# Head reordered so that both k halves precede q, staging rooms in probs swapped, and the k/q stacking semaphores split per head-in-group

A Trainium2 kernel in raw Bass, reviewed for correctness before it was run.

## The reference

~~~python
import numpy as np
import jax
import jax.numpy as jnp
def _softmax(x, axis=-1):
    return jax.nn.softmax(x, axis=axis)
def _gelu(x):
    return jax.nn.gelu(x, approximate=True)
def _silu(x):
    return jax.nn.silu(x)
def _sigmoid(x):
    return jax.nn.sigmoid(x)
def _layernorm(x, axis=-1, eps=1e-05):
    m = jnp.mean(x, axis=axis, keepdims=True)
    v = jnp.var(x, axis=axis, keepdims=True)
    return (x - m) / jnp.sqrt(v + eps)
def _scatter_add(tgt, idx, src, axis=0):
    return tgt.at[idx].add(src)
def _segment_sum(src, seg, n):
    return jax.ops.segment_sum(src, seg, n)
kernel_name = 'mk_adj_preln_d1_adj_r2_b0ef6a'
def setup_inputs(seed: int=0):
    np.random.seed(seed)
    _w = jnp.asarray
    def _rec_inputs():
        import jax
        import jax.numpy as jnp
        _gk = jax.random.key(seed)
        x = 7.22e-05 + 1 * jax.random.normal(jax.random.fold_in(_gk, 1), (8, 1024, 512), jnp.float32)
        _a = jax.random.bernoulli(jax.random.fold_in(_gk, 2), 0.0078125, (8, 1024, 1024))
        _a = jnp.logical_or(_a, jnp.swapaxes(_a, -1, -2))
        _a = jnp.logical_or(_a, jnp.eye(1024, dtype=bool))
        _af = _a.astype(jnp.float32)
        _af = _af * jax.random.uniform(jax.random.fold_in(_gk, 3), (8, 1024, 1024), jnp.float32, 0.05, 4.42607)
        adj = _af
        return (x, adj)
    x, adj = _rec_inputs()
    def _L0_gnn_setup():
        import jax, jax.numpy as jnp
        import numpy as np
        NUM_HEADS = 16
        key = jax.random.key(seed)
        ks = jax.random.split(key, 7)
        B, N, D = (16, 256, 512)
        return {'x': jax.random.normal(ks[0], (B, N, D), dtype=jnp.float32), 'spatial_encoding': jax.random.normal(ks[1], (B, N, N), dtype=jnp.float32), 'edge_encoding': jax.random.normal(ks[2], (B, N, N), dtype=jnp.float32), 'Wq': jax.random.normal(ks[3], (D, D), dtype=jnp.float32) * D ** (-0.5), 'Wk': jax.random.normal(ks[4], (D, D), dtype=jnp.float32) * D ** (-0.5), 'Wv': jax.random.normal(ks[5], (D, D), dtype=jnp.float32) * D ** (-0.5), 'Wo': jax.random.normal(ks[6], (D, D), dtype=jnp.float32) * D ** (-0.5)}
    _L0_gnn_all = _L0_gnn_setup()
    _L0_gnn_in = {k: v for k, v in _L0_gnn_all.items() if k in ('Wq', 'Wk', 'Wv', 'Wo')}
    del _L0_gnn_all
    return {'x': x, 'adj': adj, 'L0_gnn_Wq': _L0_gnn_in['Wq'], 'L0_gnn_Wk': _L0_gnn_in['Wk'], 'L0_gnn_Wv': _L0_gnn_in['Wv'], 'L0_gnn_Wo': _L0_gnn_in['Wo']}
def reference(x, adj, L0_gnn_Wq, L0_gnn_Wk, L0_gnn_Wv, L0_gnn_Wo):
    import jax
    import jax.numpy as jnp
    def _L0_gnn_ref(x, spatial_encoding, edge_encoding, Wq, Wk, Wv, Wo):
        import jax, jax.numpy as jnp
        import numpy as np
        NUM_HEADS = 16
        B, N, D = x.shape
        H = NUM_HEADS
        hd = D // H
        scale = D ** (-0.5)
        def split_heads(t):
            return t.reshape(B, N, H, hd).transpose(0, 2, 1, 3)
        q = split_heads(x @ Wq.T)
        k = split_heads(x @ Wk.T)
        v = split_heads(x @ Wv.T)
        bias = (spatial_encoding + edge_encoding)[:, None]
        a = jnp.einsum('bhnd,bhmd->bhnm', q, k) * scale + bias
        row_nonzero = jnp.any(a != 0, axis=-1, keepdims=True)
        a = jnp.where(row_nonzero, a, -jnp.inf)
        p = jax.nn.softmax(a, axis=-1)
        p = jnp.where(jnp.isnan(p), 0.0, p)
        o = jnp.einsum('bhnm,bhmd->bhnd', p, v)
        o = o.transpose(0, 2, 1, 3).reshape(B, N, D)
        return o @ Wo.T
    h = jnp.maximum(_layernorm(x, axis=-1), 0.0)
    x = x + _L0_gnn_ref(h, adj, adj, L0_gnn_Wq, L0_gnn_Wk, L0_gnn_Wv, L0_gnn_Wo)
    return x
_drawn_inputs = setup_inputs
def setup_inputs(seed=0):
    import zlib
    import numpy as np
    out = dict(_drawn_inputs(seed))
    spreads = {}
    factors = {'L0_gnn_Wq': 3.005, 'L0_gnn_Wk': 2.957}
    for name, (base, spread) in spreads.items():
        noise = np.random.default_rng([zlib.crc32(name.encode()), seed]).standard_normal(out[name].shape)
        drawn = base * np.exp(spread * noise) if base else spread * noise
        out[name] = jnp.asarray(drawn.astype(out[name].dtype))
    for name, factor in factors.items():
        out[name] = (out[name] * factor).astype(out[name].dtype)
    return out
~~~

## The kernel before

This version passed the check below.

~~~python
from contextlib import ExitStack
import concourse.bass as bass
from concourse import mybir
F32 = mybir.dt.float32
F32R = mybir.dt.float32r
ALU = mybir.AluOpType
ACT = mybir.ActivationFunctionType
P = 128
B, N, D = 8, 1024, 512
H = 16
HD = D // H
J = P // HD
G = H // J
T = N // P
KC = D // P
SLOTS = T * 8
BSLOTS = G * SLOTS
STEPS = G * T * J
EPS = 1e-5
SCALE = D ** -0.5
BIG = 3.0e38
T_LAG = 10
PV_LAG = 12
DVE_BLOCKS = (0, 3, 6)
TAIL = PV_LAG + 5
def plan():
    def four(s):
        return s, s + 1, s + 2, s + 3
    def two(s):
        return s, s, s + 1, s + 1
    parts = []
    for g in range(G):
        if g == 0:
            where = {("q", 1): two(1), ("rT", 1): (11,), ("rB", 1): (13,), ("k", 0): two(15), ("vT", 0): two(21),
                     ("v", 0): (24,), ("k", 1): two(29), ("vT", 1): two(35), ("v", 1): (38,), ("q", 0): two(43),
                     ("rT", 0): (47,), ("rB", 0): (49,)}
            for t in range(T):
                where["o", t] = two((4, 6, 8, 18, 26, 32, 40, 52)[t])
        elif g == G - 1:
            where = {("q", 1): two(1), ("k", 0): four(15), ("k", 1): four(29), ("rT", 1): (35,), ("rB", 1): (37,),
                     ("vT", 0): two(39), ("v", 0): (42,), ("q", 0): four(45), ("vT", 1): four(51), ("v", 1): (56,),
                     ("rT", 0): (59,), ("rB", 0): (61,)}
            for t in range(T):
                where["hT", t] = ((6, 8, 10, 12, 20, 22, 24, 26)[t],)
        else:
            where = {("q", 1): four(1), ("rT", 1): (9,), ("rB", 1): (13,), ("k", 0): four(15), ("vT", 0): four(21),
                     ("v", 0): (26,), ("k", 1): four(29), ("vT", 1): four(35), ("v", 1): (40,), ("q", 0): four(43),
                     ("rT", 0): (49,), ("rB", 0): (51,)}
        for unit, slots in sorted(where.items(), key=lambda kv: kv[1][0]):
            for p, s in enumerate(slots):
                parts.append((g * SLOTS + s, g, unit, p, p == len(slots) - 1))
    return parts
PLAN = plan()
def exists(g, unit, first, last):
    if first and g == 0 and (unit[0] == "o" or unit in (("rT", 1), ("rB", 1))):
        return False
    if first and g == 0 and unit == ("q", 1):
        return False
    return not (last and g == G - 1 and (unit == ("q", 0) or unit[0] in ("hT", "k", "vT", "v")))
def ranks(first, last):
    order = [(g, u) for _, g, u, p, _ in PLAN if p == 0 and exists(g, u, first, last)]
    return {x: n for n, x in enumerate(order)}
RANK = {(f, la): ranks(f, la) for f in (False, True) for la in (False, True)}
UNITS = len(RANK[False, False])
FIRST_UNITS = len(RANK[True, False])
HEAD = ([("hT", t) for t in range(4)] + [("k", 0), ("q", 0)] + [("hT", t) for t in range(4, T)]
        + [("k", 1), ("q", 1), ("vT", 0), ("v", 0), ("vT", 1), ("v", 1)])
SPLIT_AT = {0: "k", HEAD.index(("k", 0)): "q", HEAD.index(("q", 1)): "v"}
HEAD_UNITS = len(HEAD)
W_ORDER = "kvq"
FIRST_ORDER = "kqv"
SPLIT = ("hT", "k", "q")
HEAD_SPLITS = sum(u[0] in SPLIT for u in HEAD)
SPLITS = [x for x in RANK[False, False] if x[1][0] in SPLIT]
LACK = UNITS - FIRST_UNITS
def fed(b, g, unit):
    if unit == ("q", 1):
        return b, g
    return (b, g + 1) if g + 1 < G else (b + 1, 0)
def adj_gnn(nc, x, adj, wq, wk, wv, wo, ident_in, pick_in, out):
    with ExitStack() as ctx:
        def sb(name, shape, dt=F32):
            return ctx.enter_context(nc.sbuf_tensor(name, shape, dt))
        def psum(name, shape):
            return ctx.enter_context(nc.psum_tensor(name, shape, F32))
        def sem(name):
            return ctx.enter_context(nc.semaphore(name))
        ident = sb("ident", [P, P])
        pick = sb("pick", [32, 4, P], F32R)
        half = sb("half", [P, 1])
        w_part = sb("w_part", [P, 2, 2, KC, P], F32R)
        wo_sb = sb("wo_sb", [P, KC, D])
        xbuf = sb("xbuf", [P, 4, D])
        stats = sb("stats", [P, 6])
        moments = sb("moments", [P, 4, 2])
        rstd = sb("rstd", [P, 4])
        var_eps = sb("var_eps", [P, 4])
        hT_hi = sb("hT_hi", [P, KC, N], F32R)
        hT_lo = sb("hT_lo", [P, KC, N], F32R)
        part_hi = sb("part_hi", [P, D], F32R)
        part_lo = sb("part_lo", [P, D], F32R)
        k_stack = sb("k_stack", [P, 2, J, N], F32R)
        q_stack = sb("q_stack", [P, J, N], F32R)
        v_sb = sb("v_sb", [P, 2, T, P])
        adj_sb = sb("adj_sb", [P, T, N])
        probs = sb("probs", [P, 2, J, N])
        probsT = sb("probsT", [P, 4, J * P])
        neg_max = sb("neg_max", [P, 2, T * J])
        row_sum = sb("row_sum", [P, 2, T * J])
        keep = sb("keep", [P, 16])
        rinv_parts = sb("rinv_parts", [P, 32], F32R)
        rT = sb("rT", [32, P], F32R)
        oT = sb("oT", [P, G, N])
        scores = psum("scores", [P, 2, N])
        blockT = psum("blockT", [P, 2, J * P])
        o_acc = psum("o_acc", [P, D])
        side = psum("side", [P, D])
        w_split = {n: nc.dram_tensor(f"w{n}_split", (P, 2, KC, D), F32, kind="Internal").ap() for n in "qkv"}
        def chunks(room):
            return room.rearrange("p a (c o) -> p (a c) o", o=D)
        w_whole = {"k": chunks(probs[:, 0, 0:2, :]), "v": chunks(probs[:, 0, 2:4, :]),
                   "q": chunks(probs[:, 1, 0:2, :])}
        w_first = {"k": (chunks(k_stack[:, 1, 0:2, :]), chunks(k_stack[:, 1, 2:4, :])),
                   "q": (chunks(q_stack[:, 0:2, :]), chunks(q_stack[:, 2:4, :]))}
        w_first["v"] = w_first["k"]
        pick_whole = probs[0:32, 1, 2, 0:4 * P].rearrange("p (t o) -> p t o", o=P)
        part = part_hi[:, :], part_lo[:, :]
        first_part = {("k", 0): part, ("q", 1): part,
                      ("q", 0): tuple(probs[:, 0, 0, c * D:(c + 1) * D].bitcast(F32R) for c in range(2)),
                      ("k", 1): tuple(probs[:, 0, 1, c * D:(c + 1) * D].bitcast(F32R) for c in range(2))}
        const_loaded = sem("const_loaded")
        w_arrived = {n: sem(f"w{n}_arrived") for n in "qkv"}
        w_hi_set = sem("w_hi_set")
        w_lo_set = sem("w_lo_set")
        w_kept = {n: sem(f"w{n}_kept") for n in "qkv"}
        pick_loaded = sem("pick_loaded")
        pick_set = sem("pick_set")
        half_set = sem("half_set")
        passed = sem("passed")
        wo_loaded = sem("wo_loaded")
        w_loaded = [sem(f"w_loaded{i}") for i in range(2)]
        adj_loaded = [sem(f"adj_loaded{t}") for t in range(T)]
        x_loaded = [sem(f"x_loaded{i}") for i in range(4)]
        stats_done = sem("stats_done")
        moments_done = sem("moments_done")
        eps_added = sem("eps_added")
        rstd_done = sem("rstd_done")
        normed = sem("normed")
        side_computed = sem("side_computed")
        hi_split = sem("hi_split")
        side_retired = sem("side_retired")
        k_stacked = [sem(f"k_stacked{c}") for c in range(2)]
        q_stacked = [sem(f"q_stacked{c}") for c in range(2)]
        qk_done = sem("qk_done")
        max_done = sem("max_done")
        exp_done = sem("exp_done")
        block_done = sem("block_done")
        act_brought = sem("act_brought")
        dve_brought = sem("dve_brought")
        pv_done = sem("pv_done")
        o_brought = sem("o_brought")
        r_step = sem("r_step")
        r_ready = sem("r_ready")
        y_stored = [sem(f"y_stored{i}") for i in range(4)]
        block = ctx.enter_context(nc.Block())
        def wait(eng, s, value):
            if not isinstance(value, int) or value > 0:
                eng.wait_ge(s, value)
        def wait_apart(eng, s, value):
            wait(eng, s, value)
            if not isinstance(value, int):
                eng.sem_inc(passed, 1)
        def unit_index(b, first, last, g, unit):
            r = RANK[first, last][g, unit]
            if first:
                return HEAD_UNITS + r
            return b * UNITS + (HEAD_UNITS - LACK) + r
        def split_index(b, g, unit):
            return HEAD_SPLITS - 1 + b * len(SPLITS) + SPLITS.index((g, unit))
        def w_slot(g, n):
            return (g * 3 + W_ORDER.index(n) - 3) % 2
        def w_count(b, g, n):
            return (b * (G * 3 // 2) + (g * 3 + W_ORDER.index(n) - 3) // 2 + 1) * 16
        def end_index(n):
            return (B - 1) * UNITS + (HEAD_UNITS - LACK) + len(RANK[False, True]) + n
        def brought(eng, i_tile, mi):
            if mi in DVE_BLOCKS:
                wait(eng, dve_brought, i_tile * len(DVE_BLOCKS) + DVE_BLOCKS.index(mi) + 1)
            else:
                acts = [m for m in range(8) if m not in DVE_BLOCKS]
                wait(eng, act_brought, i_tile * len(acts) + acts.index(mi) + 1)
        def bodies(eng, body, tail):
            body(0, True, False)
            with eng.Fori(1, B - 1) as b:
                body(b, False, False)
            body(B - 1, False, True)
            tail()
        def units_ending(kap, first, last):
            return [(g, u) for s, g, u, _, end in PLAN if s == kap and end and exists(g, u, first, last)]
        @block.sync
        def _(sp):
            def load_x(b, t, after_norm):
                if after_norm:
                    if t >= 4:
                        wait_apart(sp, y_stored[t % 4], (b * 2 + 1) * 16)
                sp.dma_start(xbuf[:, t % 4, :], x[b, t * P:(t + 1) * P, :]).then_inc(x_loaded[t % 4], 16)
            def load_w(g, n):
                slot = w_slot(g, n)
                sp.dma_start(w_part[:, slot].bitcast(F32), w_split[n][:, :, :, g * P:(g + 1) * P]).then_inc(w_loaded[slot], 16)
            def stack_k(buf, c, index, parts=part):
                hi, lo = parts
                wait_apart(sp, side_retired, index + 1)
                for j in range(J):
                    for quad, rows in enumerate((hi, lo, hi, lo)):
                        sp.dma_start(k_stack[quad * HD:(quad + 1) * HD, buf, j, c * D:(c + 1) * D].bitcast(F32),
                                     rows[j * HD:(j + 1) * HD, :].bitcast(F32)).then_inc(k_stacked[c], 16)
            def stack_q(c, index, used, parts=part):
                hi, lo = parts
                wait_apart(sp, side_retired, index + 1)
                wait_apart(sp, qk_done, used)
                for j in range(J):
                    for quad, rows in enumerate((hi, hi, lo, lo)):
                        sp.dma_start(q_stack[quad * HD:(quad + 1) * HD, j, c * D:(c + 1) * D].bitcast(F32),
                                     rows[j * HD:(j + 1) * HD, :].bitcast(F32)).then_inc(q_stacked[c], 16)
            def keep_w(n):
                i = FIRST_ORDER.index(n)
                for half_of, done in enumerate((w_hi_set, w_lo_set)):
                    wait(sp, done, i + 1)
                    sp.dma_start(w_split[n][:, half_of], w_first[n][half_of].bitcast(F32)).then_inc(w_kept[n], 16)
            def store_y(b, t, index):
                wait_apart(sp, side_retired, index + 1)
                sp.dma_start(out[b, t * P:(t + 1) * P, :], xbuf[:, t % 4, :]).then_inc(y_stored[t % 4], 16)
            sp.dma_start(ident[:, :], ident_in).then_inc(const_loaded, 16)
            for t in range(4):
                load_x(0, t, False)
            for n in FIRST_ORDER:
                w = {"q": wq, "k": wk, "v": wv}[n]
                sp.dma_start(w_whole[n], w.rearrange("(c p) o -> p c o", p=P)).then_inc(w_arrived[n], 16)
            sp.dma_start(pick_whole, pick_in).then_inc(pick_loaded, 16)
            for t in range(4, T):
                wait(sp, side_computed, HEAD.index(("hT", t - 4)) + 1)
                load_x(0, t, False)
            stack_k(0, 0, HEAD.index(("k", 0)))
            keep_w("k")
            keep_w("q")
            for t in range(T):
                sp.dma_start(adj_sb[:, t, :], adj[0, t * P:(t + 1) * P, :]).then_inc(adj_loaded[t], 16)
            stack_k(0, 1, HEAD.index(("k", 1)), first_part["k", 1])
            wait(sp, side_computed, HEAD.index(("q", 1)) + 1)
            wait(sp, w_kept["q"], 32)
            stack_q(0, HEAD.index(("q", 0)), 0, first_part["q", 0])
            wait(sp, w_kept["k"], 32)
            load_w(1, "k")
            stack_q(1, HEAD.index(("q", 1)), 0)
            keep_w("v")
            sp.dma_start(wo_sb[:, :, :], wo.rearrange("(c p) o -> p c o", p=P)).then_inc(wo_loaded, 16)
            wait(sp, w_kept["v"], 32)
            load_w(1, "v")
            wait(sp, side_computed, HEAD.index(("vT", 1)) + 1)
            def body(b, first, last):
                for kap in range(BSLOTS):
                    g, lam = kap // SLOTS, kap % SLOTS
                    for gu, u in units_ending(kap - 1, first, last):
                        index = unit_index(b, first, last, gu, u)
                        bf, gf = fed(b, gu, u)
                        if u in (("k", 1), ("q", 1), ("vT", 1)):
                            nb, ng, nn = bf, gf, {"k": "q", "vT": "k", "q": "v"}[u[0]]
                            if u[0] != "k":
                                nb, ng = (bf, gf + 1) if gf + 1 < G else (bf + 1, 0)
                            if not (last and (ng == 0)):
                                wait_apart(sp, side_computed, index + 1)
                                load_w(ng, nn)
                        if u[0] == "k":
                            stack_k((gu + 1) % 2, u[1], index)
                        if u[0] == "q":
                            stack_q(u[1], index, b * STEPS + gu * T * J + (T * J // 2 if u[1] == 0 else 0))
                        if u[0] == "o":
                            store_y(b - 1, u[1], index)
                            if u[1] < 4:
                                load_x(b - 1, u[1] + 4, True)
                        if u[0] == "hT" and u[1] < 4:
                            wait_apart(sp, side_computed, index + 1)
                            load_x(b + 1, u[1] + 4, False)
                    if g == G - 1 and not last and lam % 8 == 7:
                        t = lam // 8
                        wait_apart(sp, max_done, b * STEPS + (g * T + t) * J + J)
                        sp.dma_start(adj_sb[:, t, :], adj[b + 1, t * P:(t + 1) * P, :]).then_inc(adj_loaded[t], 16)
                    if g == 1 and lam in (10, 12, 14, 16) and not last:
                        t = (lam - 10) // 2
                        if not first:
                            wait_apart(sp, y_stored[t], b * 2 * 16)
                        load_x(b + 1, t, False)
                    if g == G - 1 and lam in (52, 54, 56, 58):
                        t = (lam - 52) // 2
                        if last:
                            wait_apart(sp, y_stored[t], b * 2 * 16)
                        else:
                            wait_apart(sp, side_computed, unit_index(b, first, last, g, ("hT", t + 4)) + 1)
                        load_x(b, t, True)
            def tail():
                for t in range(T):
                    store_y(B - 1, t, end_index(2 + t))
                    if t < 4:
                        load_x(B - 1, t + 4, True)
                for i in range(4):
                    wait_apart(sp, y_stored[i], B * 2 * 16)
            bodies(sp, body, tail)
        @block.tensor
        def _(pe):
            def side_part(b, g, unit, p, end, index, head=False):
                kind, c = unit
                if p == 0:
                    wait(pe, side_retired, index)
                if kind == "hT":
                    wait(pe, normed, b * T + c + 1)
                    for i in range(KC):
                        last = nc.tensor.transpose(side[:, i * P:(i + 1) * P],
                                                   xbuf[:, c % 4, i * P:(i + 1) * P], ident[:, :])
                elif kind in ("k", "q", "vT"):
                    n = kind[0]
                    slot = w_slot(g, n)
                    if head:
                        if p == 0:
                            wait(pe, w_hi_set, FIRST_ORDER.index(n) + 1)
                            wait(pe, w_lo_set, FIRST_ORDER.index(n) + 1)
                        weights = [w_first[n][w][:, p, 0:P] for w in range(2)]
                    else:
                        if p == 0 and unit != ("q", 1):
                            wait(pe, w_loaded[slot], w_count(b, g, n))
                        weights = [w_part[:, slot, w, p, :] for w in range(2)]
                    for i, (w, h) in enumerate(((0, hT_hi), (0, hT_lo), (1, hT_hi))):
                        last = nc.tensor.matmul(side[:, :], weights[w], h[:, p, c * D:(c + 1) * D],
                                                start=p == 0 and i == 0, stop=p == KC - 1 and i == 2)
                elif kind == "v":
                    for i in range(4):
                        last = nc.tensor.transpose(side[:, i * P:(i + 1) * P], v_sb[:, g % 2, c * 4 + i, :],
                                                   ident[:, :])
                elif kind == "rT":
                    wait(pe, r_ready, b * G * 2 + g * 2 + c + 1)
                    last = nc.tensor.transpose(side[0:32, 0:P], rinv_parts[:, :].bitcast(F32), ident[:, :])
                elif kind == "rB":
                    for i in range(4):
                        last = nc.tensor.matmul(side[:, i * P:(i + 1) * P], pick[:, i, :], rT[:, :],
                                                start=True, stop=True)
                elif kind == "o":
                    if p == 0 and c == 0:
                        wait(pe, wo_loaded, 16)
                    last = nc.tensor.matmul(side[:, :], oT[:, p, c * P:(c + 1) * P], wo_sb[:, p, :],
                                            start=p == 0, stop=p == KC - 1)
                if end:
                    last.then_inc(side_computed, 1)
            def transposes(tile, t, mi):
                if mi == 0:
                    wait(pe, exp_done, tile * J + J)
                if mi >= 2:
                    brought(pe, tile, mi - 2)
                else:
                    brought(pe, tile - 1, mi + 6)
                for j in range(J):
                    last = nc.tensor.transpose(blockT[:, mi % 2, j * P:(j + 1) * P],
                                               probs[:, t % 2, j, mi * P:(mi + 1) * P], ident[:, :])
                last.then_inc(block_done, 1)
            def products(tile, half_index, gi, t, mi):
                brought(pe, tile, mi)
                if mi == 0 and t % 4 == 0:
                    wait(pe, o_brought, half_index)
                for j in range(J):
                    last = nc.tensor.matmul(o_acc[j * HD:(j + 1) * HD, (t % 4) * P:(t % 4 + 1) * P],
                                            v_sb[:, gi % 2, mi, j * HD:(j + 1) * HD],
                                            probsT[:, mi % 4, j * P:(j + 1) * P],
                                            start=mi == 0, stop=mi == 7, tile_position=(0, j * HD))
                last.then_inc(pv_done, 1)
            wait(pe, const_loaded, 16)
            for n, unit in enumerate(HEAD):
                for p in range(1 if unit[0] in ("hT", "v") else 4):
                    side_part(0, 0, unit, p, unit[0] in ("hT", "v") or p == 3, n, head=True)
            def body(b, first, last):
                for kap in range(BSLOTS + (TAIL if last else 0)):
                    g, t, mi = kap // SLOTS, kap % SLOTS // 8, kap % 8
                    if kap < BSLOTS and mi % 2 == 0:
                        j = mi // 2
                        s = kap // 2
                        if t % 4 == 0 and j == 0:
                            wait(pe, q_stacked[t // 4], (b * G + g + 1) * 16 * J * 4)
                        if t == 0 and j == 0:
                            for c in range(2):
                                wait(pe, k_stacked[c], (b * G + g + 1) * 16 * J * 4)
                        wait(pe, exp_done, b * STEPS + s - 1)
                        for c in range(2):
                            mm = nc.tensor.matmul(scores[:, s % 2, c * D:(c + 1) * D],
                                                  q_stack[:, j, t * P:(t + 1) * P],
                                                  k_stack[:, g % 2, j, c * D:(c + 1) * D], start=True, stop=True)
                        mm.then_inc(qk_done, 1)
                    i = kap - T_LAG
                    if not (first and i < 0) and i < BSLOTS:
                        transposes(b * G * T + i // 8, i // 8 % T, i % 8)
                    for s, gu, u, p, end in PLAN:
                        if s != kap or not exists(gu, u, first, last):
                            continue
                        if u[0] == "hT":
                            bb, gg = b + 1, 0
                        elif u[0] in ("k", "q", "vT", "v"):
                            bb, gg = fed(b, gu, u)
                        elif u in (("rT", 1), ("rB", 1)):
                            bb, gg = b, gu - 1
                        else:
                            bb, gg = b, gu
                        side_part(bb, gg, u, p, end, unit_index(b, first, last, gu, u))
                    if kap % 2 == PV_LAG % 2:
                        continue
                    for i in (kap - PV_LAG - 1, kap - PV_LAG):
                        if not (first and i < 0) and i < BSLOTS:
                            products(b * G * T + i // 8, b * G * 2 + i // 32, i // SLOTS % G, i // 8 % T, i % 8)
            def tail():
                for n, unit in enumerate([("rT", 1), ("rB", 1)] + [("o", t) for t in range(T)]):
                    for p in range(4 if unit[0] == "o" else 1):
                        side_part(B - 1, G - 1, unit, p, unit[0] != "o" or p == 3, end_index(n))
            wait(pe, pick_set, 1)
            bodies(pe, body, tail)
        @block.scalar
        def _(act):
            def retire(b, g, unit, index, hi=part[0], head=False):
                kind, c = unit
                if kind == "hT":
                    act.wait_ge(side_computed, index + 1)
                    nc.scalar.activation(hT_hi[:, :, c * P:(c + 1) * P],
                                         side[:, :].rearrange("p (i n) -> p i n", i=KC), ACT.Relu
                                         ).then_inc(hi_split, 1)
                elif kind == "vT":
                    act.wait_ge(side_computed, index + 1)
                    nc.scalar.activation(v_sb[:, g % 2, c * 4:(c + 1) * 4, :],
                                         side[:, :].rearrange("p (i n) -> p i n", i=4), ACT.Copy
                                         ).then_inc(side_retired, 1)
                elif kind == "v":
                    act.wait_ge(side_computed, index + 1)
                    nc.scalar.activation(v_sb[:, g % 2, c * 4:(c + 1) * 4, :],
                                         side[:, :].rearrange("p (i n) -> p i n", i=4), ACT.Copy
                                         ).then_inc(side_retired, 1)
                elif kind == "k":
                    act.wait_ge(side_computed, index + 1)
                    if head:
                        wait(act, w_lo_set, c)
                    elif c == 0:
                        wait(act, q_stacked[1], (b * G + g) * 16 * J * 4)
                    else:
                        wait(act, k_stacked[0], (b * G + g + 1) * 16 * J * 4)
                    nc.scalar.activation(hi, side[:, :], ACT.Copy).then_inc(hi_split, 1)
                elif kind == "q":
                    act.wait_ge(side_computed, index + 1)
                    if head:
                        if c == 0:
                            wait(act, w_lo_set, 1)
                        else:
                            wait(act, k_stacked[0], 16 * J * 4)
                    else:
                        wait(act, k_stacked[1] if c == 0 else q_stacked[0], (b * G + g + 1) * 16 * J * 4)
                    nc.scalar.activation(hi, side[:, :], ACT.Copy, scale=SCALE / 2).then_inc(hi_split, 1)
            def bring(tile, mi):
                act.wait_ge(block_done, tile * 8 + mi + 1)
                wait(act, pv_done, tile * 8 + mi - 3)
                nc.scalar.activation(probsT[:, mi % 4, :], blockT[:, mi % 2, :], ACT.Copy).then_inc(act_brought, 1)
            def bring_o(half_index, pv_count, o_used):
                act.wait_ge(pv_done, pv_count)
                wait(act, side_computed, o_used)
                nc.scalar.activation(oT[:, half_index // 2 % G, half_index % 2 * D:(half_index % 2 + 1) * D],
                                     o_acc[:, :], ACT.Copy).then_inc(o_brought, 1)
            def split_w(n):
                wait(act, w_arrived[n], 16)
                if n == "v":
                    wait(act, w_kept["k"], 32)
                nc.scalar.activation(w_first[n][0], w_whole[n], ACT.Copy).then_inc(w_hi_set, 1)
            for n, unit in enumerate(HEAD):
                if n in SPLIT_AT:
                    split_w(SPLIT_AT[n])
                retire(0, 0, unit, n, first_part.get(unit, part)[0], head=True)
            def body(b, first, last):
                for kap in range(BSLOTS + (TAIL if last else 0)):
                    g, t, mi = kap // SLOTS, kap % SLOTS // 8, kap % 8
                    i = kap - T_LAG
                    if i % 8 not in DVE_BLOCKS and not (first and i < 0) and i < BSLOTS:
                        bring(b * G * T + i // 8, i % 8)
                    if kap < BSLOTS and mi % 2 == 1:
                        j, s = mi // 2, kap // 2
                        act.wait_ge(max_done, b * STEPS + s + 1)
                        if j == 0:
                            wait(act, block_done, (b * G * T + g * T + t - 1) * 8)
                        nc.scalar.activation(probs[:, t % 2, j, :], scores[:, s % 2, :], ACT.Exp,
                                             bias=neg_max[:, g % 2, t * J + j:t * J + j + 1], scale=-1.0,
                                             accum_out=row_sum[:, g % 2, t * J + j:t * J + j + 1]
                                             ).then_inc(exp_done, 1)
                    i = kap - PV_LAG
                    if i % 32 == 31 and not (first and i < 0) and i < BSLOTS:
                        hh = i // 32
                        o_used = 0
                        if hh in (0, 1) and not first:
                            o_used = unit_index(b, first, last, 0, ("o", 4 * hh + 3)) + 1
                        bring_o(hh, (b * BSLOTS) + i + 1, o_used)
                    for gu, u in units_ending(kap, first, last):
                        bb, gg = fed(b, gu, u) if u[0] in ("k", "q", "vT", "v") else (b, gu)
                        retire(bb, gg, u, unit_index(b, first, last, gu, u))
            bodies(act, body, lambda: None)
        @block.vector
        def _(dve):
            def norm_stats(b, t):
                slot = t % 4
                wait_apart(dve, moments_done, b * T + t)
                dve.wait_ge(x_loaded[slot], norm_loads(b, t))
                nc.vector.bn_stats(stats[:, :], xbuf[:, slot, :]).then_inc(stats_done, 1)
                wait_apart(dve, stats_done, b * T + t + 1)
                nc.vector.bn_aggr(moments[:, slot, :], stats[:, :]).then_inc(moments_done, 1)
            def norm_loads(b, t):
                before = 0 if isinstance(b, int) and b == 0 else 4 * b - 2
                return (before + t // 4 + 1) * 16
            def normalise(b, t):
                slot = t % 4
                dve.wait_ge(rstd_done, b * T + t + 1)
                nc.vector.tensor_scalar(xbuf[:, slot, :], xbuf[:, slot, :], moments[:, slot, 0:1],
                                        rstd[:, slot:slot + 1], ALU.subtract, ALU.mult).then_inc(normed, 1)
            def retire(b, g, unit, index, split=0, parts=part):
                kind, c = unit
                if kind in ("k", "q"):
                    dve.wait_ge(hi_split, split + 1)
                    nc.vector.scalar_tensor_tensor(parts[1], side[:, :], 1.0 if kind == "k" else SCALE / 2,
                                                   parts[0].bitcast(F32), ALU.mult, ALU.subtract
                                                   ).then_inc(side_retired, 1)
                elif kind == "hT":
                    dve.wait_ge(hi_split, split + 1)
                    nc.vector.scalar_tensor_tensor(hT_lo[:, :, c * P:(c + 1) * P],
                                                   side[:, :].rearrange("p (i n) -> p i n", i=KC), 0.0,
                                                   hT_hi[:, :, c * P:(c + 1) * P].bitcast(F32),
                                                   ALU.max, ALU.subtract).then_inc(side_retired, 1)
                elif kind == "rT":
                    dve.wait_ge(side_computed, index + 1)
                    nc.vector.tensor_copy(rT[:, :], side[0:32, 0:P]).then_inc(side_retired, 1)
                elif kind == "rB":
                    dve.wait_ge(side_computed, index + 1)
                    dve.wait_ge(o_brought, (b * G + g) * 2 + c + 1)
                    o_half = oT[:, g % G, c * D:(c + 1) * D]
                    nc.vector.tensor_tensor(o_half, side[:, :], o_half, ALU.mult).then_inc(side_retired, 1)
                elif kind == "o":
                    dve.wait_ge(side_computed, index + 1)
                    dve.wait_ge(x_loaded[c % 4], sum_loads(b, c))
                    nc.vector.tensor_tensor(xbuf[:, c % 4, :], side[:, :], xbuf[:, c % 4, :],
                                            ALU.add).then_inc(side_retired, 1)
            def sum_loads(b, t):
                if isinstance(b, int) and b == B - 1:
                    return (b * 4 + 2 + t // 4 + 1) * 16
                return (b * 4 + 4 + t // 4 + 1) * 16
            def invert(b, g, c, transposed):
                half_index = (b * G + g) * 2 + c
                cols = slice(16 * c, 16 * c + 16)
                dve.wait_ge(exp_done, (b * G + g) * T * J + 16 * (c + 1))
                wait(dve, side_computed, transposed)
                rinv_lo = rinv_parts[:, 16:32].bitcast(F32)
                nc.vector.reciprocal(rinv_lo, row_sum[:, g % 2, cols]).then_inc(r_step, 1)
                nc.vector.tensor_scalar(keep[:, :], neg_max[:, g % 2, cols], 0.0, None,
                                        ALU.not_equal).then_inc(r_step, 1)
                dve.wait_ge(r_step, half_index * 5 + 2)
                nc.vector.scalar_tensor_tensor(keep[:, :], row_sum[:, g % 2, cols], float(N), keep[:, :],
                                               ALU.is_lt, ALU.max).then_inc(r_step, 1)
                dve.wait_ge(r_step, half_index * 5 + 3)
                nc.vector.tensor_tensor(rinv_lo, rinv_lo, keep[:, :], ALU.mult).then_inc(r_step, 1)
                dve.wait_ge(r_step, half_index * 5 + 4)
                nc.vector.tensor_copy(rinv_parts[:, 0:16], rinv_lo).then_inc(r_step, 1)
                dve.wait_ge(r_step, half_index * 5 + 5)
                nc.vector.tensor_tensor(rinv_parts[:, 16:32], rinv_lo, rinv_parts[:, 0:16].bitcast(F32),
                                        ALU.subtract).then_inc(r_ready, 1)
            nc.vector.memset(half[:, :], -0.5).then_inc(half_set, 1)
            def split_w(n):
                dve.wait_ge(w_hi_set, FIRST_ORDER.index(n) + 1)
                nc.vector.tensor_tensor(w_first[n][1], w_whole[n], w_first[n][0].bitcast(F32), ALU.subtract
                                        ).then_inc(w_lo_set, 1)
            def retire_head(n):
                unit = HEAD[n]
                retire(0, 0, unit, n, sum(u[0] in SPLIT for u in HEAD[:n]), first_part.get(unit, part))
            norm_stats(0, 0)
            for t in range(4):
                if t < 3:
                    norm_stats(0, t + 1)
                normalise(0, t)
            split_w("k")
            for t in range(4):
                retire_head(t)
            split_w("q")
            dve.wait_ge(pick_loaded, 16)
            nc.vector.tensor_copy(pick[:, :, :], pick_whole).then_inc(pick_set, 1)
            norm_stats(0, 4)
            norm_stats(0, 5)
            normalise(0, 4)
            retire_head(4)
            norm_stats(0, 6)
            normalise(0, 5)
            retire_head(5)
            norm_stats(0, 7)
            normalise(0, 6)
            normalise(0, 7)
            for n in range(6, HEAD_UNITS):
                if n in SPLIT_AT:
                    split_w(SPLIT_AT[n])
                retire_head(n)
            def body(b, first, last):
                for kap in range(BSLOTS + (TAIL if last else 0)):
                    g, t, mi = kap // SLOTS, kap % SLOTS // 8, kap % 8
                    lam = kap % SLOTS
                    if kap < BSLOTS and mi % 2 == 0:
                        j, s = mi // 2, kap // 2
                        wait_apart(dve, qk_done, b * STEPS + s + 1)
                        if g == 0 and j == 0:
                            wait_apart(dve, adj_loaded[t], (b + 1) * 16)
                        nc.vector.tensor_tensor_reduce(
                            out=scores[:, s % 2, :], in0=scores[:, s % 2, :], in1=adj_sb[:, t, :], scale=-2.0,
                            scalar=BIG, op0=ALU.add, op1=ALU.min,
                            accum_out=neg_max[:, g % 2, t * J + j:t * J + j + 1]).then_inc(max_done, 1)
                    i = kap - T_LAG
                    if i % 8 in DVE_BLOCKS and not (first and i < 0) and i < BSLOTS:
                        tile, m = b * G * T + i // 8, i % 8
                        dve.wait_ge(block_done, tile * 8 + m + 1)
                        wait(dve, pv_done, tile * 8 + m - 3)
                        nc.vector.tensor_copy(probsT[:, m % 4, :], blockT[:, m % 2, :]).then_inc(dve_brought, 1)
                    for s, gu, u, _, _ in PLAN:
                        if u[0] == "rT" and s - 2 == kap and exists(gu, u, first, last):
                            gg = gu - 1 if u[1] == 1 else gu
                            invert(b, gg, u[1], rt_last(b, first, last, gu, u))
                    if last and kap == BSLOTS + 11:
                        invert(b, G - 1, 1, unit_index(b, first, last, G - 1, ("rT", 0)) + 1)
                    if not last:
                        for t2 in range(T):
                            hs = [s for s, gu, u, _, _ in PLAN if u == ("hT", t2)][0]
                            if hs - 5 == kap:
                                norm_stats(b + 1, t2)
                            if hs - 3 == kap:
                                normalise(b + 1, t2)
                    for gu, u in units_ending(kap, first, last):
                        bb, gg = (b, gu)
                        if u[0] in ("k", "q", "vT", "v"):
                            bb, gg = fed(b, gu, u)
                        elif u[0] == "hT":
                            bb = b + 1
                        elif u[0] == "rB" and u[1] == 1:
                            bb, gg = (b, gu - 1) if gu > 0 else (b - 1, G - 1)
                        elif u[0] == "o":
                            bb = b - 1
                        retire(bb, gg, u, unit_index(b, first, last, gu, u),
                               split_index(b, gu, u) if u[0] in SPLIT else 0)
            def rt_last(b, first, last, gu, u):
                if u == ("rT", 0):
                    if first and gu == 0:
                        return 0
                    return unit_index(b, first, last, gu, ("rT", 1)) + 1
                if gu > 0:
                    return unit_index(b, first, last, gu - 1, ("rT", 0)) + 1
                return b * UNITS + (HEAD_UNITS - LACK) - (UNITS - RANK[False, False][G - 1, ("rT", 0)]) + 1
            def tail():
                retire(B - 1, G - 1, ("rT", 1), end_index(0))
                retire(B - 1, G - 1, ("rB", 1), end_index(1))
                for t in range(T):
                    retire(B - 1, G - 1, ("o", t), end_index(2 + t))
            bodies(dve, body, tail)
        @block.gpsimd
        def _(pool):
            pool.wait_ge(half_set, 1)
            with pool.Fori(0, B) as b:
                for t in range(T):
                    slot = t % 4
                    wait_apart(pool, moments_done, b * T + t + 1)
                    nc.gpsimd.tensor_scalar(var_eps[:, slot:slot + 1], moments[:, slot, 1:2], EPS, None,
                                            ALU.add).then_inc(eps_added, 1)
                    pool.wait_ge(eps_added, b * T + t + 1)
                    nc.gpsimd.tensor_tensor(rstd[:, slot:slot + 1], var_eps[:, slot:slot + 1], half[:, :],
                                            ALU.pow).then_inc(rstd_done, 1)
def kernel(x, adj, L0_gnn_Wq, L0_gnn_Wk, L0_gnn_Wv, L0_gnn_Wo):
    import numpy as np
    import concourse.bacc as bacc
    from concourse.bass_utils import run_bass_kernel_spmd
    pick = np.zeros((2, 4, J, 4, J, HD), np.float32)
    for t in range(4):
        for j in range(J):
            pick[:, t, j, t, j] = 1
    arrays = {
        "x": np.ascontiguousarray(x), "adj": np.ascontiguousarray(adj),
        "wqT": np.ascontiguousarray(np.transpose(L0_gnn_Wq)), "wkT": np.ascontiguousarray(np.transpose(L0_gnn_Wk)),
        "wvT": np.ascontiguousarray(np.transpose(L0_gnn_Wv)), "woT": np.ascontiguousarray(np.transpose(L0_gnn_Wo)),
        "ident": np.eye(P, dtype=np.float32), "pick": pick.reshape(2 * 4 * J, 4, P),
    }
    arrays = {f"in_{n}": a for n, a in arrays.items()}
    nc = bacc.Bacc("TRN2", target_bir_lowering=False, num_devices=1)
    aps = [nc.dram_tensor(n, a.shape, mybir.dt.from_np(a.dtype), kind="ExternalInput").ap() for n, a in arrays.items()]
    out = nc.dram_tensor("out", (B, N, D), F32, kind="ExternalOutput").ap()
    adj_gnn(nc, *aps, out)
    r = run_bass_kernel_spmd(nc, [arrays], core_ids=[0])
    return r.results[0]["out"]
~~~

## The change

The change shortens the start of the kernel. The first q unit moves behind all the layer-norm transposes and the second k unit, and the Vector queue interleaves the later norm steps with the first retires. Stacking now signals once per (half, j), so TensorE can begin the scores of j = 0 while the stacks of j = 1 to 3 are still arriving. The staging rooms for the whole k weights and the first parts move to the second `probs` buffer, which the early exps do not touch.

~~~diff
--- before.py
+++ after.py
@@ -62,10 +62,10 @@
     return {x: n for n, x in enumerate(order)}
 RANK = {(f, la): ranks(f, la) for f in (False, True) for la in (False, True)}
 UNITS = len(RANK[False, False])
 FIRST_UNITS = len(RANK[True, False])
-HEAD = ([("hT", t) for t in range(4)] + [("k", 0), ("q", 0)] + [("hT", t) for t in range(4, T)]
-        + [("k", 1), ("q", 1), ("vT", 0), ("v", 0), ("vT", 1), ("v", 1)])
+HEAD = ([("hT", t) for t in range(4)] + [("k", 0)] + [("hT", t) for t in range(4, T)]
+        + [("k", 1), ("q", 0), ("q", 1), ("vT", 0), ("v", 0), ("vT", 1), ("v", 1)])
 SPLIT_AT = {0: "k", HEAD.index(("k", 0)): "q", HEAD.index(("q", 1)): "v"}
 HEAD_UNITS = len(HEAD)
 W_ORDER = "kvq"
 FIRST_ORDER = "kqv"
@@ -117,18 +117,18 @@
         side = psum("side", [P, D])
         w_split = {n: nc.dram_tensor(f"w{n}_split", (P, 2, KC, D), F32, kind="Internal").ap() for n in "qkv"}
         def chunks(room):
             return room.rearrange("p a (c o) -> p (a c) o", o=D)
-        w_whole = {"k": chunks(probs[:, 0, 0:2, :]), "v": chunks(probs[:, 0, 2:4, :]),
-                   "q": chunks(probs[:, 1, 0:2, :])}
+        w_whole = {"k": chunks(probs[:, 1, 0:2, :]), "v": chunks(probs[:, 0, 2:4, :]),
+                   "q": chunks(probs[:, 0, 0:2, :])}
         w_first = {"k": (chunks(k_stack[:, 1, 0:2, :]), chunks(k_stack[:, 1, 2:4, :])),
                    "q": (chunks(q_stack[:, 0:2, :]), chunks(q_stack[:, 2:4, :]))}
         w_first["v"] = w_first["k"]
         pick_whole = probs[0:32, 1, 2, 0:4 * P].rearrange("p (t o) -> p t o", o=P)
         part = part_hi[:, :], part_lo[:, :]
         first_part = {("k", 0): part, ("q", 1): part,
-                      ("q", 0): tuple(probs[:, 0, 0, c * D:(c + 1) * D].bitcast(F32R) for c in range(2)),
-                      ("k", 1): tuple(probs[:, 0, 1, c * D:(c + 1) * D].bitcast(F32R) for c in range(2))}
+                      ("q", 0): tuple(probs[:, 1, 0, c * D:(c + 1) * D].bitcast(F32R) for c in range(2)),
+                      ("k", 1): tuple(probs[:, 1, 1, c * D:(c + 1) * D].bitcast(F32R) for c in range(2))}
         const_loaded = sem("const_loaded")
         w_arrived = {n: sem(f"w{n}_arrived") for n in "qkv"}
         w_hi_set = sem("w_hi_set")
         w_lo_set = sem("w_lo_set")
@@ -148,10 +148,10 @@
         normed = sem("normed")
         side_computed = sem("side_computed")
         hi_split = sem("hi_split")
         side_retired = sem("side_retired")
-        k_stacked = [sem(f"k_stacked{c}") for c in range(2)]
-        q_stacked = [sem(f"q_stacked{c}") for c in range(2)]
+        k_stacked = [[sem(f"k_stacked{c}{j}") for j in range(J)] for c in range(2)]
+        q_stacked = [[sem(f"q_stacked{c}{j}") for j in range(J)] for c in range(2)]
         qk_done = sem("qk_done")
         max_done = sem("max_done")
         exp_done = sem("exp_done")
         block_done = sem("block_done")
@@ -212,17 +212,17 @@
                 wait_apart(sp, side_retired, index + 1)
                 for j in range(J):
                     for quad, rows in enumerate((hi, lo, hi, lo)):
                         sp.dma_start(k_stack[quad * HD:(quad + 1) * HD, buf, j, c * D:(c + 1) * D].bitcast(F32),
-                                     rows[j * HD:(j + 1) * HD, :].bitcast(F32)).then_inc(k_stacked[c], 16)
+                                     rows[j * HD:(j + 1) * HD, :].bitcast(F32)).then_inc(k_stacked[c][j], 16)
             def stack_q(c, index, used, parts=part):
                 hi, lo = parts
                 wait_apart(sp, side_retired, index + 1)
                 wait_apart(sp, qk_done, used)
                 for j in range(J):
                     for quad, rows in enumerate((hi, hi, lo, lo)):
                         sp.dma_start(q_stack[quad * HD:(quad + 1) * HD, j, c * D:(c + 1) * D].bitcast(F32),
-                                     rows[j * HD:(j + 1) * HD, :].bitcast(F32)).then_inc(q_stacked[c], 16)
+                                     rows[j * HD:(j + 1) * HD, :].bitcast(F32)).then_inc(q_stacked[c][j], 16)
             def keep_w(n):
                 i = FIRST_ORDER.index(n)
                 for half_of, done in enumerate((w_hi_set, w_lo_set)):
                     wait(sp, done, i + 1)
@@ -379,13 +379,13 @@
                     g, t, mi = kap // SLOTS, kap % SLOTS // 8, kap % 8
                     if kap < BSLOTS and mi % 2 == 0:
                         j = mi // 2
                         s = kap // 2
-                        if t % 4 == 0 and j == 0:
-                            wait(pe, q_stacked[t // 4], (b * G + g + 1) * 16 * J * 4)
-                        if t == 0 and j == 0:
+                        if t == 0:
                             for c in range(2):
-                                wait(pe, k_stacked[c], (b * G + g + 1) * 16 * J * 4)
+                                wait(pe, k_stacked[c][j], (b * G + g + 1) * 16 * 4)
+                        if t % 4 == 0:
+                            wait(pe, q_stacked[t // 4][j], (b * G + g + 1) * 16 * 4)
                         wait(pe, exp_done, b * STEPS + s - 1)
                         for c in range(2):
                             mm = nc.tensor.matmul(scores[:, s % 2, c * D:(c + 1) * D],
                                                   q_stack[:, j, t * P:(t + 1) * P],
@@ -440,22 +440,25 @@
                     act.wait_ge(side_computed, index + 1)
                     if head:
                         wait(act, w_lo_set, c)
                     elif c == 0:
-                        wait(act, q_stacked[1], (b * G + g) * 16 * J * 4)
+                        stacked(q_stacked[1], b * G + g)
                     else:
-                        wait(act, k_stacked[0], (b * G + g + 1) * 16 * J * 4)
+                        stacked(k_stacked[0], b * G + g + 1)
                     nc.scalar.activation(hi, side[:, :], ACT.Copy).then_inc(hi_split, 1)
                 elif kind == "q":
                     act.wait_ge(side_computed, index + 1)
                     if head:
                         if c == 0:
                             wait(act, w_lo_set, 1)
                         else:
-                            wait(act, k_stacked[0], 16 * J * 4)
+                            stacked(k_stacked[0], 1)
                     else:
-                        wait(act, k_stacked[1] if c == 0 else q_stacked[0], (b * G + g + 1) * 16 * J * 4)
+                        stacked(k_stacked[1] if c == 0 else q_stacked[0], b * G + g + 1)
                     nc.scalar.activation(hi, side[:, :], ACT.Copy, scale=SCALE / 2).then_inc(hi_split, 1)
+            def stacked(parts, count):
+                for j in range(J):
+                    wait(act, parts[j], count * 16 * 4)
             def bring(tile, mi):
                 act.wait_ge(block_done, tile * 8 + mi + 1)
                 wait(act, pv_done, tile * 8 + mi - 3)
                 nc.scalar.activation(probsT[:, mi % 4, :], blockT[:, mi % 2, :], ACT.Copy).then_inc(act_brought, 1)
@@ -577,25 +580,26 @@
             for t in range(4):
                 if t < 3:
                     norm_stats(0, t + 1)
                 normalise(0, t)
+            retire_head(0)
             split_w("k")
-            for t in range(4):
-                retire_head(t)
+            retire_head(1)
+            norm_stats(0, 4)
+            retire_head(2)
+            normalise(0, 4)
+            norm_stats(0, 5)
+            retire_head(3)
+            normalise(0, 5)
+            norm_stats(0, 6)
+            retire_head(4)
+            normalise(0, 6)
+            norm_stats(0, 7)
+            normalise(0, 7)
             split_w("q")
             dve.wait_ge(pick_loaded, 16)
             nc.vector.tensor_copy(pick[:, :, :], pick_whole).then_inc(pick_set, 1)
-            norm_stats(0, 4)
-            norm_stats(0, 5)
-            normalise(0, 4)
-            retire_head(4)
-            norm_stats(0, 6)
-            normalise(0, 5)
-            retire_head(5)
-            norm_stats(0, 7)
-            normalise(0, 6)
-            normalise(0, 7)
-            for n in range(6, HEAD_UNITS):
+            for n in range(5, HEAD_UNITS):
                 if n in SPLIT_AT:
                     split_w(SPLIT_AT[n])
                 retire_head(n)
             def body(b, first, last):
~~~

## The check

The check is the build for the chip, then a run in the instruction-level simulator with its race detector on. The run must end, and the outputs must be finite and agree with the reference within bounds. The ways it can end:

A. it passes
B. a data race: two accesses to the same memory (SBUF, PSUM or DRAM) that nothing orders, a PSUM bank conflict among them
C. a semaphore race: a wait that different increments can meet, or an increment or clear that is not ordered with a wait and can change what the wait sees
D. deadlock or hang: instructions wait on each other for ever, whether the build finds the cycle, the simulator stops, or the run times out
E. NaN or inf turns up in an output or on the way
F. wrong values: finite, but they differ from the reference by more than the check allows
G. a read of memory that was never written or still holds another tile's data, or an access out of bounds
H. the build refuses the kernel: no space, an operand or instruction that the hardware rules do not allow, or a check of the builder such as low-precision accumulation
I. the chip stops the program with an error

## The review, before the run

The new HEAD is hT0–3 (0–3), k0 (4), hT4–7 (5–8), k1 (9), q0 (10), q1 (11), vT0 (12), v0, vT1, v1. `HEAD_UNITS` stays 16 and `HEAD_SPLITS` stays 12, so `unit_index`, `split_index` and `end_index` do not shift. `SPLIT_AT` becomes {0: k, 4: q, 11: v}.

**Least trusted: the staging rooms in `probs` against the earlier exp.** TensorE now waits only for stack j before scoring j. An exp of tile 0 can therefore run while the DMAs of j = 1..3 still read the first parts.
- Those parts now live in `probs[:, 1, 0]` (q0) and `probs[:, 1, 1]` (k1), while tile 0 writes `probs[:, 0, j]`.
- The first exp into buffer 1 is s = 4. It waits for max_done 5, hence qk_done 5. TensorE reaches that only after passing `k_stacked[0..1][0..3]` and `q_stacked[0][0..3]`, so every such DMA has landed.
- In the old room this would have raced; the move closes it.

**Parts over the whole k weights.** `w_whole["k"]` fills `probs[:, 1, 0:2]`. ScalarE writes k1's and q0's high parts there after `wait(act, w_lo_set, c)` with c = 1 and `wait(act, w_lo_set, 1)`. Both follow the Vector subtraction that last reads the room. `pick_whole` is row 2 and is untouched.

**q and v weights in `probs[:, 0]`.** Their last readers are the ScalarE and Vector splits. Vector's splits wait for ScalarE's through `w_hi_set` and precede max_done 1 in program order, and so both precede the first exp.

**Counts.** Each (c, j) gets four DMAs of 16 per round, and every wait is `(round) * 16 * 4`. The TensorE, ScalarE and SP uses are all converted. At t = 0 each j waits for both k halves and q half 0; at t = 4 each j waits for q half 1.

**Could a later round's increments meet an earlier wait?**
- The k waits end at slot 6, and the next k0 is computed from slot 15.
- The `q_stacked[0]` waits end at slot 6, and the next q0 starts at 43 or later.
- The `q_stacked[1]` waits end at slot 38, and the next q1 comes in the next group.
- ScalarE's `stacked` waits for all four j before `part_hi` is overwritten, as the single semaphore did.

**w_first rooms.** ScalarE's v split, before q1, overwrites k_stack buffer 1. It comes after side_computed 10 (k1 done) and `w_kept["k"]` 32. `stack_q(0, …)` overwrites the q weights only after side_computed 12 and `w_kept["q"]` 32.

**Deadlock in the head, walked in order.**
- Vector `retire_head(0)` needs hi_split 1, and ScalarE first does `split_w("k")`, which needs only a load.
- `split_w("k")` on Vector precedes k0, and TensorE waits there for w_lo_set 1.
- `norm_stats(0, 4..7)` need x loads released at side_computed 1..4. Each is reachable from the retires already queued: stats 5 follows retire 2 and stats 6 follows retire 3.
- `retire_head(4)` needs ScalarE's q split (a load only) and k0. k0 needs side_retired 4.
- TensorE hT4 needs normed 5, which is issued before retire 3. Vector's q split follows normalise 7, and q0 at index 10 waits for w_lo_set 2.
- SP's `keep_w("q")` waits for w_lo_set 2, and nothing Vector needs before that sits behind it in SP.
- ScalarE's v split needs `w_kept["k"]`, issued before SP's next block on side_retired 10. No cycle appears.

**Norm buffers.** `stats` is guarded by moments_done. For `moments` and `rstd`, slot reuse at t + 4 follows `normalise(t)`, which waited for rstd_done. `normed` still counts in t order.

**side bank.** TensorE waits for side_retired, ScalarE for side_computed, and Vector for hi_split at the k, q and hT units and for side_computed at the rT, rB and o units. `retire_head` uses split = n for n ≤ 11, which matches the new order.

**Build.** There are about 66 semaphores in place of 54, against the 256 on the core, of which some are reserved. `stacked` is defined after `retire` but before any call. Tensor sizes are unchanged, and so are the arithmetic and its numerics. The longest new run of waits is five, on ScalarE; each is an ordinary `wait_ge`.

Chances: A 0.89, B 0.04, C 0.02, D 0.02, E 0.003, F 0.01, G 0.005, H 0.01, I 0.002.

Forecast: A

## The result

The version passed the check.

## An earlier try

An earlier version of this change failed with a data race:

~~~text
RaceCondition: Single-core race (core 0)
WRITE(probs) without proper synchronization with prior op READ(probs) that updates q_stacked01 to 32, but this WRITE only waited on q_stacked01 >= 0. The prior op is SDMA packets on HWDGE queue of SP (qSPDynamicHW) engines 0,1,2,3,4,5,6,7,8,9,10,11,12,13,14,15 (#62 on engine 0).
Prior Instruction I-127 :  SP DMACopy out=[dt.float32@q_stack_set+132096:[[4096, 32], [1, 512]]] in=[dt.float32@probs_set+262144:[[8192, 32], [1, 512]]] queue=qSPDynamicHW mode=Copy oob_is_err=True cce_op=AluOpType.bypass single_packet=False ant_dge_precooked=False  update:S[q_stacked01]+=16
Current Instruction I-13557 : ACT Activation wait:S[max_done]>=1 out=[dt.float32@probs_set:[[8192, 128], [1, 1024]], dt.float32@row_sum_set:[[64, 128], [1, 1]]] in=[dt.float32@scores_set:[[2048, 128], [1, 1024]], dt.float32@neg_max_set:[[64, 128], [1, 1]], -1, 0] func=ActivationFunctionType.Exp  update:S[exp_done]++1
~~~

From that version to this one:

~~~diff
--- before.py
+++ after.py
@@ -118,16 +118,16 @@
         w_split = {n: nc.dram_tensor(f"w{n}_split", (P, 2, KC, D), F32, kind="Internal").ap() for n in "qkv"}
         def chunks(room):
             return room.rearrange("p a (c o) -> p (a c) o", o=D)
-        w_whole = {"k": chunks(probs[:, 0, 0:2, :]), "v": chunks(probs[:, 0, 2:4, :]),
-                   "q": chunks(probs[:, 1, 0:2, :])}
+        w_whole = {"k": chunks(probs[:, 1, 0:2, :]), "v": chunks(probs[:, 0, 2:4, :]),
+                   "q": chunks(probs[:, 0, 0:2, :])}
         w_first = {"k": (chunks(k_stack[:, 1, 0:2, :]), chunks(k_stack[:, 1, 2:4, :])),
                    "q": (chunks(q_stack[:, 0:2, :]), chunks(q_stack[:, 2:4, :]))}
         w_first["v"] = w_first["k"]
         pick_whole = probs[0:32, 1, 2, 0:4 * P].rearrange("p (t o) -> p t o", o=P)
         part = part_hi[:, :], part_lo[:, :]
         first_part = {("k", 0): part, ("q", 1): part,
-                      ("q", 0): tuple(probs[:, 0, 0, c * D:(c + 1) * D].bitcast(F32R) for c in range(2)),
-                      ("k", 1): tuple(probs[:, 0, 1, c * D:(c + 1) * D].bitcast(F32R) for c in range(2))}
+                      ("q", 0): tuple(probs[:, 1, 0, c * D:(c + 1) * D].bitcast(F32R) for c in range(2)),
+                      ("k", 1): tuple(probs[:, 1, 1, c * D:(c + 1) * D].bitcast(F32R) for c in range(2))}
         const_loaded = sem("const_loaded")
         w_arrived = {n: sem(f"w{n}_arrived") for n in "qkv"}
         w_hi_set = sem("w_hi_set")
~~~

## Why

**The staging rooms in `probs`, which the earlier try decides.** TensorE now waits per j: `wait(pe, k_stacked[c][j], (b * G + g + 1) * 16 * 4)` and `wait(pe, q_stacked[t // 4][j], ...)`. Scores for j = 0 can therefore start while the copies for j = 1 to 3 are still reading the first parts.

In the earlier try the first part of q0 lay in `probs[:, 0, 0]`. The reported read starts at `probs_set+262144`. One partition of `probs` holds 8192 elements, so this is partition 32, column 0, which is the high part's rows for j = 1. The destination offset 132096 is 32 × 4096 + 1024, which is quadrant 1, j = 1, half 0. That makes it the second copy counted by `q_stacked01`, hence "to 32". The write is the Exp with `max_done>=1` into offset 0, which is step 0. Nothing on its path waits for `q_stacked01`.

In this version the parts lie in `probs[:, 1, 0]` and `probs[:, 1, 1]`. The exp writes `probs[:, t % 2, j, :]`, so its first write to buffer 1 is at t = 1, j = 0, which is step 4.
- ScalarE waits there for `max_done` 5.
- Vector gives that only after `qk_done` 5.
- TensorE reaches its fifth scores only after all four j of `k_stacked[0]`, `k_stacked[1]` and `q_stacked[0]`.

All staged reads have then landed. The first part of q1 is in `part_hi` and `part_lo`, outside `probs`.

**Parts over whole weights.** `w_whole["k"]` moved to `probs[:, 1, 0:2]` together with the parts. ScalarE's `wait(act, w_lo_set, c)` for k1 and `wait(act, w_lo_set, 1)` for q0 still name the split that last reads that room. The q and v weights in `probs[:, 0]` are read only by splits: Vector's wait for ScalarE's through `w_hi_set` and precede the first `max_done` in Vector's order, and the first exp waits for that `max_done`.

**Counts.** Each (c, j) gets four copies of 16 per round, and each wait asks for 64 per round. The `stacked` helper waits for all four j before ScalarE overwrites a part. Waiting on j = 0 alone there would leave rows 32 to 127 of the part open to overwriting during their copies (not run). TensorE's `q_stacked[0]` and `k_stacked` waits end at slot 6 of a group. The next k0 begins at slot 15 and the next q0 at slot 43 or later.

**Head order.** On Vector, `split_w("k")` stands before `retire_head(4)`. TensorE's k0 waits for `w_lo_set` 1, and `retire_head(4)` needs k0 through `hi_split`. With those two Vector steps exchanged, Vector would wait at the retire for k0 while k0 waited for the split queued behind that retire: a deadlock (not run).

`SPLIT_AT` has the q split at index 4, so the loop must start past it, as `for n in range(5, HEAD_UNITS)` does. A start at 4 would issue that split and that retire a second time and shift the counts (not run).

q1 is still the last unit to read the q weights, so SP's `HEAD.index(("q", 1)) + 1` still guards the q weights in `q_stack`.

**What is not settled.** The two moves in `probs` were made together. No run shows the parts moved without the weights. Nothing shown measures whether the head became faster.

## On a chip

The simulator pass gives no timing on a chip, so the gain from starting j = 0 early is not shown. The high and low parts rely on how float32r rounds, and nothing shown compares that with the chip. The DMA page of the Trainium skill, "DMA: Bandwidth & Descriptors", supports the waits: only the full completion count means that all data has landed, and the code waits for all four copies of a round.

## The review in hindsight

The forecast was right. The deciding step was the one under "Least trusted": "An exp of tile 0 can therefore run while the DMAs of j = 1..3 still read the first parts." It then followed the first exp into buffer 1, s = 4, back through `max_done` 5 and `qk_done` 5 to TensorE's waits on every j.

The first half of its sentence "In the old room this would have raced; the move closes it" is what the earlier try showed: the first Exp against a copy counted by `q_stacked01`.

The walk of the head also holds against the code: `split_w("k")` before k0's retire, the x loads released at `side_computed` 1 to 4, and `retire_head`'s split index equal to n up to index 11. The semaphore totals of 54 and 66 count out. No real flaw was found.

## What to carry to other kernels

When one wait for a whole set of copies is split into waits per piece, list everything that the old wait also protected, above all the source buffers of the copies. Find the first later writer of each source and count its semaphore chain back to the last piece. Here the first exp needed only piece 0, so the sources were moved to a buffer whose first later writer comes after all the pieces.
